# A change to a kernel

A Trainium2 kernel in raw Bass. Each change is traced through the code before it is run; then its result is given, and at the end why.

## The inputs

From the reference program:

~~~python
kernel_name = 'mk_decoder_preln_d1_seqx_r8_6d1da4'
~~~

The reference program's inputs, by name, type and shape:

~~~text
x: float32 [4, 512, 128]
ctx_1024: float32 [4, 77, 128]
mask_BxS2_ik0: int32 [4, 77]
L0_attn_Wq: float32 [128, 128]
L0_attn_bq: float32 [128]
L0_attn_Wk: float32 [128, 128]
L0_attn_bk: float32 [128]
L0_attn_Wv: float32 [128, 128]
L0_attn_bv: float32 [128]
L0_attn_Wo: float32 [128, 128]
L0_attn_bo: float32 [128]
L0_xattn_Wq: float32 [128, 128]
L0_xattn_bq: float32 [128]
L0_xattn_Wk: float32 [128, 128]
L0_xattn_bk: float32 [128]
L0_xattn_Wv: float32 [128, 128]
L0_xattn_bv: float32 [128]
L0_ffn_gate_weight: float32 [8, 128]
L0_ffn_w_gate: float32 [8, 64, 128]
L0_ffn_w_up: float32 [8, 64, 128]
L0_ffn_w_down: float32 [8, 128, 64]
L0_ffn_ws_gate: float32 [128, 128]
L0_ffn_ws_up: float32 [128, 128]
L0_ffn_ws_down: float32 [128, 128]
~~~

## The kernel

This version passes the check below. Parts that the changes do not touch are left out, as marked.

~~~python
import struct
from contextlib import ExitStack
import concourse.bass as bass
from concourse import mybir
ALU = mybir.AluOpType
ACT = mybir.ActivationFunctionType
AX_X = mybir.AxisListType.X
F32 = mybir.dt.float32
BF16 = mybir.dt.bfloat16
I32 = mybir.dt.int32
U32 = mybir.dt.uint32
P = 128
B = 4
N = 512
NT = N // P
H = 16
DK = P // H
NK = 77
E = 8
FC = 5
NPART = 3
QK = NPART * NPART * DK
ROWX = 96
KM = 96
KS = ROWX + NPART
KMX = ROWX + NPART
# ... lines 27 to 31 left out
START = 1
FAR = -1e30
MAX_TILES = [(qt, g, k) for qt, k in enumerate((4, 2, 1, 1)) for g in range(0, 4, k)]
NM = len(MAX_TILES)
XMAX_TILES = [(qt, h, n) for qt in range(NT) for h, n in ((0, 6), (6, 5), (11, 5))]
PIECES = ([[(g, 0, 0)] for g in range(4)]
          + [[(g, 1, 0), (g, 3, 384)] for g in range(4)]
          + [[(0, 2, 0), (1, 2, 256)], [(2, 2, 0), (3, 2, 256)]])
# ... lines 40 to 48 stand in the diff
def heads(half, e):
    return slice(8 * half + e, 8 * half + 8, 2)
def head(half, e, g):
    return 8 * half + 2 * g + e
def on_pool(t):
    return t % TPG in POOL_TILES
def set_tiles(s):
    return range(TPG * (s // 3) + SETS[s % 3][0], TPG * (s // 3) + SETS[s % 3][1])
# ... lines 57 to 60 left out
def first(b):
    return isinstance(b, int) and b == 0
BANK_USES = (4 + 4 * (NM + 1)) // 2
def front_uses(b):
    return 0 if first(b) else BANK_USES * b - 6
def max_uses(b, grp, last=False):
    if grp == 0:
        return BANK_USES * b + 2
    return BANK_USES * b + 8 + 6 * (grp - 1) + (2 if grp == 3 and not last else 0)
# ... lines 70 to 89 stand in the diff
            slot(i, s=b, c=None if first(b) else b - 1, last=last)
        for i in range(HEAD):
            slot(i, s=None if last else b + 1, c=b, e=None if first(b) else b - 1)
    for i in range(HEAD):
# ... lines 94 to 103 left out
def decoder_layer(nc, x, ctx_in, mask, wq, wk, wv, wo, wxq, wxk, wxv, bias_cols, bias_rows,
# ... lines 105 to 108 left out
    with ctx:
# ... lines 110 to 131 left out
        id_f = sb("id_f", [P, P])
        id_b = sb("id_b", [P, P], BF16)
        diag_f = sb("diag_f", [P, P])
        diag_b = sb("diag_b", [P, P], BF16)
        dec = sb("dec", [P, 3, N])
        sel_f = sb("sel_f", [P, 4, P])
        sel_b = sb("sel_b", [P, 4, P], BF16)
# ... lines 139 to 151 left out
        xn = sb("xn", [P, NT, P])
# ... lines 153 to 157 left out
        Qs = sb("Qs", [P, H, N], BF16)
        Ks = sb("Ks", [P, H, N], BF16)
        Vs = sb("Vs", [P, NT, H, 32])
        v_sb = sb("v_sb", [P, NT, P])
        mx = sb("mx", [P, NT, 4])
# ... lines 163 to 168 left out
        at = sb("at", [P, NT, P])
# ... lines 170 to 176 left out
        Kx = sb("Kx", [P, H, P], BF16)
        Vx = sb("Vx", [P, H, 32])
        statsx = sb("statsx", [P, NT, 6])
        mvx = sb("mvx", [P, NT, 2])
        vex = sb("vex", [P, NT])
        rstdx = sb("rstdx", [P, NT])
# ... lines 183 to 187 left out
        Qx = sb("Qx", [P, H, N], BF16)
# ... lines 189 to 193 left out
        Nx = sb("Nx", [P, 2, N])
        denx = sb("denx", [P, NT * 4, 2])
        atx = sb("atx", [P, NT, P])
        x2 = sb("x2", [P, NT, P])
# ... lines 198 to 207 left out
        comb_part = sb("comb_part", [P, NT, P // E, E], BF16)
        combT = sb("combT", [P, N], BF16)
        xe = sb("xe", [P, NT, P])
# ... lines 211 to 215 left out
        bank = [ctx.enter_context(nc.psum_tensor(f"bank{i}", [P, N], F32)) for i in range(8)]
        sc_bank = bank[0:2]
        mx_bank = bank[2:4]
        s_bank = bank[4]
        c_bank = bank[5:7]
        x_bank = bank[7]
# ... lines 222 to 229 left out
        s_ln = sem("s_ln")
# ... lines 231 to 233 left out
        s_tr = sem("s_tr")
# ... lines 235 to 237 left out
        stack_in = [sem("stack_in0"), sem("stack_in1")]
        max_ready = sem("max_ready")
        mb_free = [sem("mb_free0"), sem("mb_free1")]
        mx_split = sem("mx_split")
# ... lines 242 to 250 left out
        mask_rows = sem("mask_rows")
        ctx_in_s = sem("ctx_in_s")
        x_ln = sem("x_ln")
        x_rstd = sem("x_rstd")
        c_ready = sem("c_ready")
# ... lines 256 to 259 left out
        xk_in = sem("xk_in")
        xq_in = sem("xq_in")
# ... lines 262 to 264 left out
        xb_ready = sem("xb_ready")
        xb_free = sem("xb_free")
        x_norm = sem("x_norm")
        g_sig = sem("g_sig")
        g_step = sem("g_step")
        tanh_done = sem("tanh_done")
        gate_done = sem("gate_done")
# ... lines 272 to 282 left out
        def _(sp):
# ... lines 284 to 315 left out
            def stacks_in(b, half):
# ... lines 317 to 358 left out
            def x_max_rows(b):
                sp.wait_ge(xb_free, START + 8 * b + 1)
# ... lines 361 to 370 left out
            sp.wait_ge(mask_out, 16)
            def slot(i, s=None, c=None, e=None, last=False):
                if s is not None:
# ... lines 374 to 386 stand in the diff
                        stacks_in(s, 1)
                if c is not None:
                    if i == 1:
                        x_keys(c)
                    elif i == 3:
# ... lines 392 to 397 stand in the diff
            parts_out(0)
            stacks_in(0, 0)
            stacks_in(0, 1)
            s_max_rows(0, 0, False)
            batches(sp, slot)
            sp.wait_ge(y_out, START + 16 * B)
# ... lines 404 to 469 left out
        def _(act):
            act.wait_ge(w_in, 16 * N_W)
            def copy(dst, src, signal):
                act.activation(dst, src, ACT.Copy).then_inc(signal, 1)
            def s_front(b):
# ... lines 475 to 480 stand in the diff
                    act.wait_ge(s_split, START + 6 * b)
                    ps = mx_bank[1 - i]
                    act.activation(qk_f[:, i, :], ps[:, :], ACT.Identity, bias=bcol[:, i:i + 1])
                    act.activation(part[:, 0, :], ps[:, :], ACT.Identity, bias=bcol[:, i:i + 1])\
                       .then_inc(mb_free[1 - i], 1)
            def s_max_row(b, grp):
                act.wait_ge(mx_tr, START + 4 * b + grp + 1)
                act.wait_ge(max_row, START + 128 * b + 32 * grp)
                copy(mxT[:, :], mx_bank[1][0:NPART * 4, 0:N // 2].bitcast(BF16), mb_free[1])
            def s_exp(b, i, t):
                act.wait_ge(sc_ready, START + TILES * b + t + 1)
                act.wait_ge(pv_done, START + (max(i - 2, 0) if first(b) else SLOTS * b + i - 2))
                act.activation(Ps[:, t % TPG, :], sc_bank[t % 2][:, :], ACT.Exp, scale=SCALE)\
                   .then_inc(exp_done, 1)
            def s_out(b, half):
                act.wait_ge(pv_done, START + SLOTS * b + 6 * half + 6)
                if not first(b):
                    act.wait_ge(c_ready, START + c_written(b - 1, XMAX))
                copy(Nh[:, half, :], s_bank[:, :], sb_free)
# ... lines 500 to 516 stand in the diff
                   .then_inc(c_free[XQ % 2], 1)
            def c_max_row(b):
                act.wait_ge(xb_ready, START + 10 * b + 1)
                act.wait_ge(xmax_row, START + 32 * b)
                copy(mxxT[:, :], x_bank[0:NPART * H, 0:N // 2].bitcast(BF16), xb_free)
            def c_exp(b, t):
                u = XSCORE + t
                act.wait_ge(c_ready, START + c_written(b, u))
                act.wait_ge(xpv_done, START + 4 * b + max(t // 4 - 1, 0))
                act.activation(Px[:, t % 8, :], c_bank[u % 2][:, :], ACT.Exp, scale=SCALE)\
                   .then_inc(c_free[u % 2], 1)
            def c_out(b, half):
                act.wait_ge(xpv_done, START + 4 * b + 2 * half + 2)
                copy(Nx[:, half, :], x_bank[:, :], xb_free)
# ... lines 531 to 581 stand in the diff
        def _(dve):
            for stack in (Ks, Qx, Kx):
# ... lines 584 to 615 left out
            def norm_apply(src, m, r, dst, steps, at, scale_sem, scale_at):
# ... lines 617 to 622 left out
            def s_stats(b):
                dve.wait_ge(x_in, START + 16 * b + 16)
                norm_stats(xin, stats, mv, s_ln, 3 * b)
            def s_apply(b):
                dve.wait_ge(s_tr, START + b)
                norm_apply(xin, mv, rstd, xn, s_ln, 3 * b, s_rstd, 2 * b + 2)
            def s_front(b):
                n = front_uses(b)
                dve.wait_ge(scr_out, START + 48 * b)
                for i, part in ((0, q_part), (1, k_part)):
                    dve.wait_ge(mb_free[1 - i], START + n + 1 + i)
                    dve.tensor_tensor(qk_r[:, i, :], qk_f[:, i, :], part[:, 0, :], ALU.subtract)\
                       .then_inc(s_split, 1)
                for i, part in ((0, q_part), (1, k_part)):
                    dve.wait_ge(s_split, START + 6 * b + 1 + i)
                    dve.tensor_copy(part[:, 1, :], qk_r[:, i, :]).then_inc(s_split, 1)
                for i, part in ((0, q_part), (1, k_part)):
                    dve.wait_ge(s_split, START + 6 * b + 3 + i)
                    dve.tensor_tensor(part[:, 2, :], qk_r[:, i, :], part[:, 1, :], ALU.subtract)\
                       .then_inc(s_split, 1)
                dve.wait_ge(s_proj, START + 3 * b + 3)
# ... lines 644 to 661 stand in the diff
                    split(mx, mx_r, mx_part, mx_split, 16 * b + 4 * grp)
            def split(src, rest, part, steps, at):
                dve.tensor_copy(part[:, :, 0, :], src[:, :, :]).then_inc(steps, 1)
                dve.wait_ge(steps, START + at + 1)
                dve.tensor_tensor(rest[:, :, :], src[:, :, :], part[:, :, 0, :], ALU.subtract).then_inc(steps, 1)
                dve.wait_ge(steps, START + at + 2)
                dve.tensor_copy(part[:, :, 1, :], rest[:, :, :]).then_inc(steps, 1)
                dve.wait_ge(steps, START + at + 3)
                dve.tensor_tensor(part[:, :, 2, :], rest[:, :, :], part[:, :, 1, :], ALU.subtract)\
                   .then_inc(steps, 1)
            def s_decay(b, t):
                if not on_pool(t):
                    dve.wait_ge(exp_done, START + TILES * b + t + 1)
                    dve.tensor_tensor(Ps[:, t % TPG, :], Ps[:, t % TPG, :], dec[:, kind_of(t), :],
                                      ALU.mult).then_inc(dec_dve, 1)
            def normalise(b, half, ps, d, dst, ready, ready_at, steps, steps_at, free):
# ... lines 678 to 689 left out
            def s_tail(b, half):
                u = HALF[half]
                if half:
                    dve.wait_ge(c_free[HALF[0] % 2], START + c_uses(b, HALF[0]) + 1)
                normalise(b, half, c_bank[u % 2], den, at, c_ready, c_written(b, u), s_norm, 2 * b + half,
                          c_free[u % 2])
            def s_result(b):
                dve.wait_ge(c_ready, START + c_written(b, OUT_PROJ))
                dve.wait_ge(xb_done, START + b + 1)
                dve.wait_ge(x_norm, START + 3 * b)
                dve.tensor_tensor(x1[:, :, :], c_bank[OUT_PROJ % 2][:, :].rearrange("p (t d) -> p t d", d=P),
                                  xb[:, :, :], ALU.add).then_inc(c_free[OUT_PROJ % 2], 1)
            def c_keys(b):
# ... lines 703 to 715 left out
            def c_stats(b):
                dve.wait_ge(c_free[OUT_PROJ % 2], START + c_uses(b, OUT_PROJ) + 1)
                norm_stats(x1, statsx, mvx, x_ln, 6 * b)
            def c_apply(b):
                norm_apply(x1, mvx, rstdx, xn2, x_ln, 6 * b, x_rstd, 4 * b + 2)
            def c_front(b):
# ... lines 722 to 728 left out
            def c_max(b, n):
                qt, h, k = XMAX_TILES[n]
                u = XMAX + n
                dve.wait_ge(c_ready, START + c_written(b, u))
                dve.tensor_reduce(mxx[:, qt, h:h + k],
                                  c_bank[u % 2][:, 0:k * NK].rearrange("p (h k) -> p h k", k=NK),
                                  axis=AX_X, op=ALU.max, negate=True).then_inc(c_free[u % 2], 1)
            def c_max_split(b):
# ... lines 737 to 748 stand in the diff
                dve.wait_ge(x_norm, START + 3 * b + 3)
                norm_stats(x2, statsx, mvx, x_ln, 6 * b + 3)
            def routing(b):
                at = 12 * b
                dve.wait_ge(xb_free, START + 8 * b + 7)
                dve.tensor_scalar(sg[:, :, :], eg[:, :, :], 1.0, None, ALU.add).then_inc(g_step, 1)
                dve.wait_ge(g_step, START + at + 1)
                dve.reciprocal(eg[:, :, :], sg[:, :, :]).then_inc(g_step, 1)
                dve.wait_ge(g_step, START + at + 2)
# ... lines 758 to 760 left out
                last.then_inc(g_step, 1)
                dve.wait_ge(g_step, START + at + 3)
# ... lines 763 to 778 left out
                last.then_inc(g_step, 1)
                dve.wait_ge(g_step, START + at + 7)
                dve.tensor_tensor(comb_f[:, :, :], comb[:, 0], comb[:, 1], ALU.add).then_inc(g_step, 1)
                dve.wait_ge(g_step, START + at + 8)
                split(comb_f, comb_r, comb_part, g_step, at + 8)
            def expert(b, c):
                dve.wait_ge(tanh_done, START + FC * b + c + 1)
                dve.scalar_tensor_tensor(ga[:, :], th[:, :], 1.0, c_bank[0][:, :],
                                         ALU.add, ALU.mult).then_inc(c_free[0], 1)
                dve.wait_ge(c_ready, START + e_written(b, c, 1))
# ... lines 789 to 794 stand in the diff
                    dve.tensor_tensor(hm[:, c, :], hm[:, c, :], x_bank[:, :], ALU.mult)\
                       .then_inc(gate_done, 1)
            def result(b):
                dve.wait_ge(down_done, START + b + 1)
                dve.wait_ge(y_out, START + 16 * b)
# ... lines 800 to 862 stand in the diff
                mm(mx_bank[0][:, :], w_sb[:, WK, :], xnT[:, :]).then_inc(s_proj, 1)
                pe.wait_ge(mb_free[1], START + n + 1)
# ... lines 865 to 886 stand in the diff
                for t in range(NT):
                    ins = pe.transpose(mx_bank[1][:, P // 2 * t:P // 2 * (t + 1)].bitcast(BF16),
                                       mx_part[:, t].rearrange("p i h -> p (i h)"), id_b[:, :])
                ins.then_inc(mx_tr, 1)
            def s_scores(b, t):
                half, e = GROUPS[t // TPG]
# ... lines 893 to 904 left out
            def s_values(b, s):
                half, e = GROUPS[s // 3]
# ... lines 907 to 919 left out
            def c_use(b, u):
                pe.wait_ge(c_free[u % 2], START + c_uses(b, u))
                return c_bank[u % 2]
            def s_tail(b, half):
                pe.wait_ge(sb_free, START + 2 * b + 1 + half)
                ps = c_use(b, HALF[half])
                for t in range(NT):
                    last = pe.transpose(ps[:, P * t:P * t + P], Nh[:, half, P * t:P * t + P], id_f[:, :])
                last.then_inc(c_ready, 1)
            def s_at(b):
                pe.wait_ge(c_free[HALF[1] % 2], START + c_uses(b, HALF[1]) + 1)
                ps = c_use(b, AT)
                for t in range(NT):
                    last = pe.transpose(ps[:, P * t:P * t + P], at[:, t, :], id_f[:, :])
                last.then_inc(c_ready, 1)
            def s_out_proj(b):
                pe.wait_ge(c_free[AT % 2], START + c_uses(b, AT) + 1)
                ps = c_use(b, OUT_PROJ)
# ... lines 938 to 970 stand in the diff
                for t in range(NT):
                    last = pe.transpose(x_bank[:, P // 2 * t:P // 2 * (t + 1)].bitcast(BF16),
                                        mxx_part[:, t].rearrange("p i h -> p (i h)"), id_b[:, :])
                last.then_inc(xb_ready, 1)
            def c_score(b, t):
                if t == 0:
                    pe.wait_ge(xmax_row, START + 32 * b + 32)
                h = head(t // 8, t // 4 % 2, t % 4)
                ps = c_use(b, XSCORE + t)
                mm(ps[:, :], Kx[0:KSX, h, :], Qx[0:KSX, h, :]).then_inc(c_ready, 1)
            def c_values(b, v):
                for k in range(2):
                    pe.wait_ge(c_free[k], START + c_uses(b, XSCORE + 4 * v) + 2)
                if v % 2 == 0:
                    pe.wait_ge(xb_free, START + 8 * b + 1 + v // 2)
                for g in range(4):
# ... lines 987 to 1004 stand in the diff
                last.then_inc(xb_ready, 1)
            def expert(b, c):
# ... lines 1007 to 1025 stand in the diff
                for t in range(NT):
                    for c in range(FC):
                        last = mm(x_bank[:, P * t:P * t + P], hm[:, c, P * t:P * t + P], wd_sb[:, c, :],
                                  start=c == 0, stop=c == FC - 1)
                last.then_inc(down_done, 1)
            pe.wait_ge(w_in, 16 * N_W)
            pe.wait_ge(mask_in, 48)
# ... lines 1033 to 1092 stand in the diff
    import concourse.bacc as bacc
    from concourse.bass_utils import run_bass_kernel_spmd as run
    a = {k: np.ascontiguousarray(v) for k, v in inputs.items()}
# ... lines 1096 to 1125 left out
~~~

## The check

Each version is built for the chip and then run in the instruction-level simulator with its race detector on. The run must end, and the outputs must be finite and agree with the reference within bounds. A version can fail by a data race, a semaphore race, a deadlock, NaN or inf, wrong values, a read of memory that it has not written, or a refusal by the build. The simulator fills memory that was never written with NaN and refuses most reads of bytes that still belong to an earlier tile.

## Change 1, to the kernel above

~~~diff
--- before.py
+++ after.py
@@ -40,9 +40,12 @@
 SETS = [(0, 4), (4, 8), (8, 10)]
 GROUPS = [(half, e) for half in range(2) for e in range(2)]
 SLOTS = 3 * len(GROUPS)
-HEAD = SLOTS // 4
-X_SCORES = {7: (0,), 8: (1, 2), 9: (3,)}
-EXPERTS = {1: (0, 1), 2: (2, 3, 4)}
+STEPS = 4
+HEAD = SLOTS // 3
+X_MAX = {(4, 3): (0, 1), (5, 1): (2, 3), (5, 2): (4, 5), (5, 3): (6, 7), (6, 0): (8, 9), (6, 1): (10, 11)}
+X_SCORES = {(7, 2): (0,), (7, 3): (1,), (8, 0): (2, 3), (8, 1): (4, 5), (8, 2): (6, 7), (8, 3): (8, 9),
+            (9, 0): (10,), (9, 1): (11,), (9, 2): (12,), (9, 3): (13,), (10, 0): (14,), (10, 1): (15,)}
+X_VALUES = {(8, 2): 0, (9, 0): 1, (9, 3): 2, (10, 3): 3}
 TPG = len(PIECES)
 TILES = TPG * len(GROUPS)
 POOL_TILES = (0, 3, 5, 8)
@@ -70,20 +73,33 @@
 C_USES = 36
 CT, KV, AT, OUT_PROJ, XNT, XQ, XMAX, XSCORE = 1, 2, 4, 5, 6, 7, 8, 20
 HALF = (0, 3)
+BETWEEN = (4, 6, 6, 7, 7)
 def pairs_before(b, u):
-    return 0 if first(b) else 0 if u < 5 else 2 if u == 5 else FC
+    return 0 if first(b) else sum(n <= u for n in BETWEEN)
 def c_uses(b, u):
     return (0 if first(b) else (C_USES // 2 + FC) * b - FC) + u // 2 + pairs_before(b, u)
 def c_written(b, u):
     return (0 if first(b) else (C_USES + 2 * FC) * b - 2 * FC) + u + 2 * pairs_before(b, u) + 1
 def between(b, c):
-    return 0 if isinstance(b, int) and b == B - 1 else 5 if c < 2 else 6
+    return 0 if isinstance(b, int) and b == B - 1 else BETWEEN[c]
 def e_uses(b, c, k):
     return (C_USES // 2 + FC) * (b + 1) - FC + (between(b, c) + 1 - k) // 2 + c
 def e_written(b, c, k):
     return (C_USES + 2 * FC) * (b + 1) - 2 * FC + between(b, c) + 2 * c + k + 1
-def max_part(i):
-    return (range(0, NM // 2), range(NM // 2, NM), range(0))[i % 3]
+def s_tiles(i, j):
+    tiles = set_tiles(i)
+    return tiles[j:j + 1] if i % 3 < 2 else tiles if j == 0 else ()
+def maxima(i, j):
+    if i % 3 < 2:
+        return (3 + 4 * (i % 3) + j,)
+    if i == 5:
+        return range(3) if j == 3 else ()
+    return (j - 1,) if j else ()
+def max_group(s, i):
+    grp = i // 3 + 1 + (i % 3 == 2)
+    return s + grp // 4, grp % 4
+def max_stage(i, last):
+    return not (last and i >= SLOTS - 4)
 def batches(engine, slot):
     def body(b, last=False):
         for i in range(HEAD, SLOTS):
@@ -374,13 +390,11 @@
                     if i % 3 == 2 and not (last and i == 11):
                         s_max_rows(s + (i == 11), (i // 3 + 1) % 4, last)
                     if not last:
-                        if i == 3:
+                        if i == 4:
                             load_x(s + 1)
-                        elif i == 5:
+                        elif i == 6:
                             parts_out(s + 1)
-                        elif i == 6:
-                            stacks_in(s + 1, 0)
-                    if i == 11:
+                    if i == 10:
                         load_ctx(s)
                         mask_row(s)
                     elif i == 0 and not first(s):
@@ -392,6 +406,8 @@
                         x_queries(c)
                     elif i == 6:
                         x_max_rows(c)
+                if s is not None and not last and i == 6:
+                    stacks_in(s + 1, 0)
                 if e is not None and i == HEAD - 1:
                     store_y(e)
             load_x(0)
@@ -475,6 +491,7 @@
                 act.wait_ge(s_tr, START + b + 1)
                 act.wait_ge(s_proj, START + 3 * b)
                 copy(xnT[:, :], mx_bank[0][:, :], mb_free[0])
+            def s_queries_keys(b):
                 for i, part in ((0, q_part), (1, k_part)):
                     act.wait_ge(s_proj, START + 3 * b + 1 + i)
                     act.wait_ge(scr_out, START + 48 * b)
@@ -500,17 +517,19 @@
             def s_at(b):
                 act.wait_ge(c_ready, START + c_written(b, AT))
                 copy(atT[:, :], c_bank[AT % 2][:, :], c_free[AT % 2])
-            def c_keys(b):
+            def c_context(b):
                 act.wait_ge(c_ready, START + c_written(b, CT))
                 copy(cT[:, :], c_bank[CT % 2][:, 0:NK], c_free[CT % 2])
+            def c_keys(b):
                 act.wait_ge(c_ready, START + c_written(b, KV))
                 act.wait_ge(xscr_out, START + 48 * b)
                 act.activation(kx_f[:, :], c_bank[KV % 2][:, 0:NK], ACT.Identity, bias=bcol[:, 3:4])
                 act.activation(kx_part[:, 0, :], c_bank[KV % 2][:, 0:NK], ACT.Identity, bias=bcol[:, 3:4])\
                    .then_inc(kx_ready, 1)
-            def c_front(b):
+            def c_norm(b):
                 act.wait_ge(c_ready, START + c_written(b, XNT))
                 copy(xn2T[:, :], c_bank[XNT % 2][:, :], c_free[XNT % 2])
+            def c_queries(b):
                 act.wait_ge(c_ready, START + c_written(b, XQ))
                 act.activation(qx_f[:, :], c_bank[XQ % 2][:, :], ACT.Identity, bias=bcol[:, 2:3])
                 act.activation(qx_part[:, 0, :], c_bank[XQ % 2][:, :], ACT.Identity, bias=bcol[:, 2:3])\
@@ -531,51 +550,70 @@
             def experts_in(b):
                 act.wait_ge(xb_ready, START + 10 * b + 4)
                 copy(xeT[:, :], x_bank[:, :], xb_free)
+            def logits(b):
                 act.wait_ge(xb_ready, START + 10 * b + 5)
                 act.activation(eg[:, :, :], x_bank[:, 0:NT * E].rearrange("p (t e) -> p t e", e=E),
                                ACT.Exp, scale=-1.0).then_inc(xb_free, 1)
             def expert(b, c):
                 act.wait_ge(c_ready, START + e_written(b, c, 0))
                 act.activation(th[:, :], c_bank[0][:, :], ACT.Tanh, scale=0.5).then_inc(tanh_done, 1)
-                if c == 0:
-                    act.wait_ge(xb_ready, START + 10 * b + 6)
-                    copy(combT[0:NPART * E, :], x_bank[0:NPART * E, 0:N // 2].bitcast(BF16), xb_free)
+            def weights(b):
+                act.wait_ge(xb_ready, START + 10 * b + 6)
+                copy(combT[0:NPART * E, :], x_bank[0:NPART * E, 0:N // 2].bitcast(BF16), xb_free)
             def slot(i, s=None, c=None, e=None, last=False):
-                if s is not None and i % 3 == 2 and not (last and i == 11):
-                    s_max_row(s + (i == 11), (i // 3 + 1) % 4)
-                if c is not None:
-                    if i == 6:
-                        c_max_row(c)
-                    elif i == 9:
-                        c_out(c, 0)
-                s_tiles = [] if s is None else list(set_tiles(i))
-                c_tiles = [] if c is None else [4 * x + j for x in X_SCORES.get(i, ()) for j in range(4)]
-                for j in range(max(len(s_tiles), len(c_tiles))):
-                    if j < len(s_tiles):
-                        s_exp(s, i, s_tiles[j])
-                    if j < len(c_tiles):
-                        c_exp(c, c_tiles[j])
-                if s is not None:
-                    if i == 6:
-                        s_out(s, 0)
-                    elif i == 5 and not last:
-                        s_front(s + 1)
-                if c is not None:
-                    if i == 0:
-                        s_out(c, 1)
-                        c_keys(c)
-                    elif i == 1:
-                        s_at(c)
-                    elif i == 3:
-                        c_front(c)
-                    elif i == 10:
-                        c_out(c, 1)
-                if e is not None:
-                    if i == 0:
-                        experts_in(e)
-                    for k in EXPERTS.get(i, ()):
-                        expert(e, k)
+                for j in range(STEPS):
+                    at = (i, j)
+                    if s is not None:
+                        for t in s_tiles(i, j):
+                            s_exp(s, i, t)
+                        if i % 3 == 2 and j == 0 and not (last and i == 11):
+                            s_max_row(s + (i == 11), (i // 3 + 1) % 4)
+                        if at == (6, 2):
+                            s_out(s, 0)
+                        elif not last:
+                            if at == (5, 1):
+                                s_front(s + 1)
+                            elif at == (5, 2):
+                                s_queries_keys(s + 1)
+                    if c is not None:
+                        for t in X_SCORES.get(at, ()):
+                            c_exp(c, t)
+                        if at == (0, 2):
+                            s_out(c, 1)
+                            c_context(c)
+                        elif at == (0, 3):
+                            c_keys(c)
+                        elif at == (1, 1):
+                            s_at(c)
+                        elif at == (2, 3):
+                            c_norm(c)
+                        elif at == (3, 1):
+                            c_queries(c)
+                        elif at == (6, 3):
+                            c_max_row(c)
+                        elif at == (9, 1):
+                            c_out(c, 0)
+                        elif at == (10, 3):
+                            c_out(c, 1)
+                    if e is not None:
+                        if at == (0, 1):
+                            experts_in(e)
+                        elif at == (0, 3):
+                            logits(e)
+                        elif at == (1, 0):
+                            expert(e, 0)
+                        elif at == (1, 2):
+                            weights(e)
+                        elif at == (2, 0):
+                            expert(e, 1)
+                        elif at == (2, 1):
+                            expert(e, 2)
+                        elif at == (2, 3):
+                            expert(e, 3)
+                        elif at == (3, 0):
+                            expert(e, 4)
             s_front(0)
+            s_queries_keys(0)
             s_max_row(0, 0)
             batches(act, slot)
         @block.vector
@@ -644,18 +682,17 @@
                 dve.wait_ge(v_in, START + b)
                 dve.tensor_copy(v_sb[:, :, :], mx_bank[1][:, :].rearrange("p (t d) -> p t d", d=P))\
                    .then_inc(mb_free[1], 1)
-            def s_max(b, grp, part, last):
+            def s_max(b, grp, n, last):
                 base = max_uses(b, grp, last)
-                for n in part:
-                    qt, g, k = MAX_TILES[n]
-                    dve.wait_ge(max_ready, START + 4 * NM * b + NM * grp + n + 1)
-                    if n == 0:
-                        dve.wait_ge(mx_split, START + 16 * b + 4 * grp)
-                    w = P * (qt + 1)
-                    dve.tensor_reduce(mx[:, qt, g:g + k],
-                                      mx_bank[n % 2][:, 0:k * w].rearrange("p (h k) -> p h k", k=w),
-                                      axis=AX_X, op=ALU.max, negate=True).then_inc(mb_free[n % 2], 1)
-                if NM - 1 in part:
+                qt, g, k = MAX_TILES[n]
+                dve.wait_ge(max_ready, START + 4 * NM * b + NM * grp + n + 1)
+                if n == 0:
+                    dve.wait_ge(mx_split, START + 16 * b + 4 * grp)
+                w = P * (qt + 1)
+                dve.tensor_reduce(mx[:, qt, g:g + k],
+                                  mx_bank[n % 2][:, 0:k * w].rearrange("p (h k) -> p h k", k=w),
+                                  axis=AX_X, op=ALU.max, negate=True).then_inc(mb_free[n % 2], 1)
+                if n == NM - 1:
                     dve.wait_ge(mb_free[0], START + base + (NM + 1) // 2)
                     dve.wait_ge(mb_free[1], START + base + NM // 2)
                     dve.wait_ge(mx_tr, START + 4 * b + grp)
@@ -737,12 +774,12 @@
                 for k in range(2):
                     dve.wait_ge(c_free[k], START + c_uses(b, XSCORE))
                 split(mxx, mxx_r, mxx_part, xmx_split, 4 * b)
-            def c_tail(b):
-                for half in range(2):
-                    if half:
-                        dve.wait_ge(xb_free, START + 8 * b + 4)
-                    normalise(b, half, x_bank, denx, atx, xb_ready, 10 * b + 2 + half, x_norm,
-                              3 * b + half, xb_free)
+            def c_tail(b, half):
+                if half:
+                    dve.wait_ge(xb_free, START + 8 * b + 4)
+                normalise(b, half, x_bank, denx, atx, xb_ready, 10 * b + 2 + half, x_norm,
+                          3 * b + half, xb_free)
+            def c_result(b):
                 dve.wait_ge(xb_free, START + 8 * b + 5)
                 dve.wait_ge(y_ready, START + b)
                 dve.tensor_tensor(x2[:, :, :], x1[:, :, :], atx[:, :, :], ALU.add).then_inc(x_norm, 1)
@@ -789,6 +826,7 @@
                 dve.wait_ge(c_free[0], START + e_uses(b, c, 0) + 1)
                 dve.scalar_tensor_tensor(hm[:, c, :], ga[:, :], 0.5, c_bank[1][:, :],
                                          ALU.mult, ALU.mult).then_inc(c_free[1], 1)
+            def expert_weight(b, c):
                 if c < FC - 1:
                     dve.wait_ge(xb_ready, START + 10 * b + 7 + c)
                     dve.wait_ge(c_free[1], START + e_uses(b, c, 1) + 1)
@@ -800,63 +838,91 @@
                 dve.tensor_tensor(yo[:, :, :], x_bank[:, :].rearrange("p (t d) -> p t d", d=P), x2[:, :, :],
                                   ALU.add).then_inc(y_ready, 1)
             def slot(i, s=None, c=None, e=None, last=False):
-                tiles = [] if s is None else list(set_tiles(i))
-                maxima = [] if s is None or last and i > 8 else list(max_part(i))
-                for j in range(max(len(tiles) + 1, len(maxima))):
-                    if j < len(maxima):
-                        s_max(s + (i > 8), (i // 3 + 1) % 4, maxima[j:j + 1], last)
-                    if 0 < j <= len(tiles):
-                        s_decay(s, tiles[j - 1])
-                if c is not None and i == 5:
-                    for n in range(len(XMAX_TILES)):
-                        c_max(c, n)
-                    c_max_split(c)
-                if s is not None and not last:
-                    if i == 4:
-                        s_stats(s + 1)
-                        s_apply(s + 1)
-                    elif i == 5:
-                        s_front(s + 1)
-                if c is not None:
-                    if i == 0:
-                        s_tail(c, 0)
-                        c_keys(c)
-                    elif i == 1:
-                        s_tail(c, 1)
-                    elif i == 2:
-                        s_result(c)
-                        c_stats(c)
-                    elif i == 3:
-                        c_apply(c)
-                        c_front(c)
-                    elif i == 11:
-                        c_tail(c)
-                if e is not None:
-                    if i == 0:
-                        norm_apply(x2, mvx, rstdx, xe, x_ln, 6 * e + 3, x_rstd, 4 * e + 4)
-                        routing(e)
-                    for k in EXPERTS.get(i, ()):
-                        expert(e, k)
-                    if i == HEAD - 1:
-                        result(e)
+                for j in range(STEPS):
+                    at = (i, j)
+                    if s is not None:
+                        if max_stage(i, last):
+                            for n in maxima(i, j):
+                                s_max(*max_group(s, i), n, last)
+                        if j:
+                            for t in s_tiles(i, j - 1):
+                                s_decay(s, t)
+                        if j == STEPS - 1:
+                            for t in s_tiles(i, j):
+                                s_decay(s, t)
+                        if not last:
+                            if at == (4, 3):
+                                s_stats(s + 1)
+                            elif at == (5, 0):
+                                s_apply(s + 1)
+                            elif at == (5, 2):
+                                s_front(s + 1)
+                    if c is not None:
+                        for n in X_MAX.get(at, ()):
+                            c_max(c, n)
+                        if at == (0, 1):
+                            s_tail(c, 0)
+                        elif at == (0, 3):
+                            c_keys(c)
+                        elif at == (1, 0):
+                            s_tail(c, 1)
+                        elif at == (2, 0):
+                            s_result(c)
+                            c_stats(c)
+                        elif at == (2, 2):
+                            c_apply(c)
+                        elif at == (3, 2):
+                            c_front(c)
+                        elif at == (6, 1):
+                            c_max_split(c)
+                        elif at == (11, 0):
+                            c_tail(c, 0)
+                        elif at == (11, 2):
+                            c_tail(c, 1)
+                            c_result(c)
+                    if e is not None:
+                        if at == (0, 0):
+                            norm_apply(x2, mvx, rstdx, xe, x_ln, 6 * e + 3, x_rstd, 4 * e + 4)
+                        elif at == (0, 3):
+                            routing(e)
+                        elif at == (1, 1):
+                            expert(e, 0)
+                        elif at == (1, 3):
+                            expert_weight(e, 0)
+                        elif at == (2, 1):
+                            expert(e, 1)
+                            expert_weight(e, 1)
+                        elif at == (2, 2):
+                            expert(e, 2)
+                            expert_weight(e, 2)
+                        elif at == (3, 0):
+                            expert(e, 3)
+                            expert_weight(e, 3)
+                        elif at == (3, 1):
+                            expert(e, 4)
+                        elif at == (3, 3):
+                            result(e)
             s_stats(0)
             s_apply(0)
             s_front(0)
-            s_max(0, 0, range(NM), False)
+            for n in range(NM):
+                s_max(0, 0, n, False)
+            for n in range(3):
+                s_max(0, 1, n, False)
             batches(dve, slot)
         @block.tensor
         def _(pe):
             def mm(dst, lhsT, rhs, start=True, stop=True):
                 return pe.matmul(dst, lhsT, rhs, start=start, stop=stop, skip_group_check=True)
-            def s_front(b, part):
+            def s_front(b):
                 n = front_uses(b)
-                if part == 0:
-                    pe.wait_ge(s_ln, START + 3 * b + 3)
-                    pe.wait_ge(mb_free[0], START + n)
-                    for t in range(NT):
-                        last = pe.transpose(mx_bank[0][:, P * t:P * t + P], xn[:, t, :], id_f[:, :])
-                    last.then_inc(s_tr, 1)
-                    return
+                pe.wait_ge(s_ln, START + 3 * b + 3)
+                pe.wait_ge(mb_free[0], START + n)
+                for t in range(NT):
+                    last = pe.transpose(mx_bank[0][:, P * t:P * t + P], xn[:, t, :], id_f[:, :])
+                last.then_inc(s_tr, 1)
+            def s_project(b):
+                n = front_uses(b)
                 pe.wait_ge(mb_free[0], START + n + 1)
                 pe.wait_ge(mb_free[1], START + n)
                 mm(mx_bank[1][:, :], w_sb[:, WQ, :], xnT[:, :]).then_inc(s_proj, 1)
@@ -865,22 +931,20 @@
                 for t in range(NT):
                     last = mm(mx_bank[1][:, P * t:P * t + P], xnT[:, P * t:P * t + P], w_sb[:, WV, :])
                 last.then_inc(s_proj, 1)
-            def s_max(b, grp, part, last):
+            def s_max(b, grp, n, last):
                 half, e = GROUPS[grp]
-                base = max_uses(b, grp, last)
-                for n in part:
-                    qt, g0, k = MAX_TILES[n]
-                    w = P * (qt + 1)
-                    if n == 0:
-                        pe.wait_ge(stack_in[half], START + 96 * b + 96)
-                    pe.wait_ge(mb_free[n % 2], START + base + n // 2)
-                    for i in range(k):
-                        h = head(half, e, g0 + i)
-                        mm(mx_bank[n % 2][:, w * i:w * i + w], Qs[0:KM, h, P * qt:P * qt + P],
-                           Ks[0:KM, h, 0:w], stop=False)
-                        ins = mm(mx_bank[n % 2][:, w * i + w - P:w * i + w], id_b[:, :], diag_b[:, :],
-                                 start=False)
-                    ins.then_inc(max_ready, 1)
+                qt, g0, k = MAX_TILES[n]
+                w = P * (qt + 1)
+                if n == 0:
+                    pe.wait_ge(stack_in[half], START + 96 * b + 96)
+                pe.wait_ge(mb_free[n % 2], START + max_uses(b, grp, last) + n // 2)
+                for i in range(k):
+                    h = head(half, e, g0 + i)
+                    mm(mx_bank[n % 2][:, w * i:w * i + w], Qs[0:KM, h, P * qt:P * qt + P],
+                       Ks[0:KM, h, 0:w], stop=False)
+                    ins = mm(mx_bank[n % 2][:, w * i + w - P:w * i + w], id_b[:, :], diag_b[:, :],
+                             start=False)
+                ins.then_inc(max_ready, 1)
             def s_max_turn(b, grp, last):
                 pe.wait_ge(mx_split, START + 16 * b + 4 * grp + 4)
                 pe.wait_ge(mb_free[1], START + max_uses(b, grp, last) + NM // 2)
@@ -938,33 +1002,36 @@
                 for t in range(NT):
                     last = mm(ps[:, P * t:P * t + P], atT[:, P * t:P * t + P], w_sb[:, WO, :])
                 last.then_inc(c_ready, 1)
-            def c_keys(b):
+            def c_context(b):
                 ps = c_use(b, CT)
                 pe.wait_ge(ctx_in_s, START + 16 * b + 16)
                 pe.transpose(ps[:, 0:NK], cin[:, :], id_f[0:NK, 0:NK]).then_inc(c_ready, 1)
+            def c_keys(b):
                 pe.wait_ge(c_free[CT % 2], START + c_uses(b, CT) + 1)
                 ps = c_use(b, KV)
                 mm(ps[:, 0:NK], w_sb[:, WXK, :], cT[:, :])
                 mm(ps[0:NK, P:2 * P], cT[:, :], w_sb[:, WXV, :]).then_inc(c_ready, 1)
-            def c_front(b):
+            def c_norm(b):
                 pe.wait_ge(x_ln, START + 6 * b + 3)
                 ps = c_use(b, XNT)
                 for t in range(NT):
                     last = pe.transpose(ps[:, P * t:P * t + P], xn2[:, t, :], id_f[:, :])
                 last.then_inc(c_ready, 1)
+            def c_queries(b):
                 pe.wait_ge(c_free[XNT % 2], START + c_uses(b, XNT) + 1)
                 ps = c_use(b, XQ)
                 mm(ps[:, :], w_sb[:, WXQ, :], xn2T[:, :]).then_inc(c_ready, 1)
-            def c_max(b):
-                pe.wait_ge(xk_in, START + 48 * b + 48)
-                pe.wait_ge(mask_rows, START + 48 * b + 48)
-                pe.wait_ge(xq_in, START + 48 * b + 48)
-                for n, (qt, h0, k) in enumerate(XMAX_TILES):
-                    ps = c_use(b, XMAX + n)
-                    for i in range(k):
-                        last = mm(ps[:, NK * i:NK * i + NK], Qx[0:KMX, h0 + i, P * qt:P * qt + P],
-                                  Kx[0:KMX, h0 + i, 0:NK])
-                    last.then_inc(c_ready, 1)
+            def c_max(b, n):
+                if n == 0:
+                    pe.wait_ge(xk_in, START + 48 * b + 48)
+                    pe.wait_ge(mask_rows, START + 48 * b + 48)
+                    pe.wait_ge(xq_in, START + 48 * b + 48)
+                qt, h0, k = XMAX_TILES[n]
+                ps = c_use(b, XMAX + n)
+                for i in range(k):
+                    last = mm(ps[:, NK * i:NK * i + NK], Qx[0:KMX, h0 + i, P * qt:P * qt + P],
+                              Kx[0:KMX, h0 + i, 0:NK])
+                last.then_inc(c_ready, 1)
             def c_max_turn(b):
                 pe.wait_ge(xmx_split, START + 4 * b + 4)
                 pe.wait_ge(y_ready, START + b)
@@ -987,18 +1054,18 @@
                     last = mm(x_bank[32 * g:32 * g + 32, :], Vx[:, head(v // 2, v % 2, g), :],
                               Px[:, 4 * (v % 2) + g, :], start=v % 2 == 0, stop=v % 2 == 1)
                 last.then_inc(xpv_done, 1)
-            def c_tail(b):
-                for half in range(2):
-                    pe.wait_ge(xb_free, START + 8 * b + 3 + half)
-                    for t in range(NT):
-                        last = pe.transpose(x_bank[:, P * t:P * t + P], Nx[:, half, P * t:P * t + P], id_f[:, :])
-                    last.then_inc(xb_ready, 1)
+            def c_tail(b, half):
+                pe.wait_ge(xb_free, START + 8 * b + 3 + half)
+                for t in range(NT):
+                    last = pe.transpose(x_bank[:, P * t:P * t + P], Nx[:, half, P * t:P * t + P], id_f[:, :])
+                last.then_inc(xb_ready, 1)
             def experts_in(b):
                 pe.wait_ge(x_ln, START + 6 * b + 6)
                 pe.wait_ge(xb_free, START + 8 * b + 5)
                 for t in range(NT):
                     last = pe.transpose(x_bank[:, P * t:P * t + P], xe[:, t, :], id_f[:, :])
                 last.then_inc(xb_ready, 1)
+            def logits(b):
                 pe.wait_ge(xb_free, START + 8 * b + 6)
                 for t in range(NT):
                     last = mm(x_bank[:, E * t:E * t + E], xeT[:, P * t:P * t + P], gate_sb[:, :])
@@ -1007,19 +1074,19 @@
                 for k, w in enumerate((wg_sb, wu_sb)):
                     pe.wait_ge(c_free[k], START + e_uses(b, c, k))
                     mm(c_bank[k][:, :], w[:, P * c:P * c + P], xeT[:, :]).then_inc(c_ready, 1)
-                if c == 0:
-                    pe.wait_ge(g_step, START + 12 * b + 12)
-                    pe.wait_ge(xb_free, START + 8 * b + 7)
-                    for t in range(NT):
-                        last = pe.transpose(x_bank[:, P // 2 * t:P // 2 * (t + 1)].bitcast(BF16),
-                                            comb_part[:, t].rearrange("p i e -> p (i e)"), id_b[:, :])
-                    last.then_inc(xb_ready, 1)
-                if c < FC - 1:
-                    if c:
-                        pe.wait_ge(gate_done, START + 4 * b + c)
-                    else:
-                        pe.wait_ge(xb_free, START + 8 * b + 8)
-                    mm(x_bank[:, :], sel_b[:, c, :], combT[:, :]).then_inc(xb_ready, 1)
+            def weights(b):
+                pe.wait_ge(g_step, START + 12 * b + 12)
+                pe.wait_ge(xb_free, START + 8 * b + 7)
+                for t in range(NT):
+                    last = pe.transpose(x_bank[:, P // 2 * t:P // 2 * (t + 1)].bitcast(BF16),
+                                        comb_part[:, t].rearrange("p i e -> p (i e)"), id_b[:, :])
+                last.then_inc(xb_ready, 1)
+            def expert_weight(b, c):
+                if c:
+                    pe.wait_ge(gate_done, START + 4 * b + c)
+                else:
+                    pe.wait_ge(xb_free, START + 8 * b + 8)
+                mm(x_bank[:, :], sel_b[:, c, :], combT[:, :]).then_inc(xb_ready, 1)
             def experts_out(b):
                 pe.wait_ge(gate_done, START + 4 * b + 4)
                 pe.wait_ge(c_free[1], START + e_uses(b, FC - 1, 1) + 1)
@@ -1033,60 +1100,84 @@
             pe.wait_ge(preset, 3)
             pe.wait_ge(set_up, 1)
             def slot(i, s=None, c=None, e=None, last=False):
-                tiles = [] if s is None else list(set_tiles(i))
-                maxima = [] if s is None or last and i > 8 else list(max_part(i))
-                if s is not None and i % 3 == 2 and not (last and i == 11):
-                    s_max_turn(s + (i == 11), (i // 3 + 1) % 4, last)
-                if c is not None and i == 6:
-                    c_max_turn(c)
-                c_sets = () if c is None else X_SCORES.get(i, ())
-                c_tiles = [4 * x + j for x in c_sets for j in range(4)]
-                if c is not None and i in (9, 10):
-                    c_values(c, i - 7)
-                for j in range(max(len(maxima), len(tiles), len(c_tiles), 3)):
-                    if j < len(tiles):
-                        s_scores(s, tiles[j])
-                    if j < len(maxima):
-                        s_max(s + (i > 8), (i // 3 + 1) % 4, maxima[j:j + 1], last)
-                    if j < len(c_tiles):
-                        c_score(c, c_tiles[j])
-                    if j == 1:
-                        if i == 0 and c is not None:
+                for j in range(STEPS):
+                    at = (i, j)
+                    if s is not None:
+                        for t in s_tiles(i, j):
+                            s_scores(s, t)
+                        if i and j == (1 if i % 3 < 2 else 0):
+                            s_values(s, i - 1)
+                        if i % 3 == 2 and j == 0 and not (last and i == 11):
+                            s_max_turn(s + (i == 11), (i // 3 + 1) % 4, last)
+                        if not last:
+                            if at == (5, 1):
+                                s_front(s + 1)
+                            elif at == (5, 2):
+                                s_project(s + 1)
+                        if max_stage(i, last):
+                            for n in maxima(i, j):
+                                s_max(*max_group(s, i), n, last)
+                    if c is not None:
+                        for n in X_MAX.get(at, ()):
+                            c_max(c, n)
+                        if at in X_VALUES:
+                            c_values(c, X_VALUES[at])
+                        for t in X_SCORES.get(at, ()):
+                            c_score(c, t)
+                        if at == (0, 0):
+                            s_tail(c, 0)
+                        elif at == (0, 1):
                             s_values(c, SLOTS - 1)
-                        elif i and s is not None:
-                            s_values(s, i - 1)
-                    if c is not None and i == 8 and j in (3, 7):
-                        c_values(c, j // 4)
-                if s is not None and not last and i == 5:
-                    s_front(s + 1, 0)
-                if c is not None and i == 5:
-                    c_max(c)
-                if s is not None and not last and i == 5:
-                    s_front(s + 1, 1)
-                if c is not None:
-                    if i == 0:
-                        s_tail(c, 0)
-                        c_keys(c)
-                    elif i == 1:
-                        s_tail(c, 1)
-                        s_at(c)
-                    elif i == 2:
-                        s_out_proj(c)
-                    elif i == 3:
-                        c_front(c)
-                    elif i == 11:
-                        c_tail(c)
-                if e is not None:
-                    if i == 0:
-                        experts_in(e)
-                    for k in EXPERTS.get(i, ()):
-                        expert(e, k)
-                    if i == HEAD - 1:
-                        experts_out(e)
-            s_front(0, 0)
-            s_front(0, 1)
-            s_max(0, 0, range(NM), False)
+                            c_context(c)
+                        elif at == (0, 2):
+                            c_keys(c)
+                        elif at == (0, 3):
+                            s_tail(c, 1)
+                        elif at == (1, 1):
+                            s_at(c)
+                        elif at == (1, 3):
+                            s_out_proj(c)
+                        elif at == (2, 3):
+                            c_norm(c)
+                        elif at == (3, 1):
+                            c_queries(c)
+                        elif at == (6, 3):
+                            c_max_turn(c)
+                        elif at == (11, 0):
+                            c_tail(c, 0)
+                        elif at == (11, 2):
+                            c_tail(c, 1)
+                    if e is not None:
+                        if at == (0, 0):
+                            experts_in(e)
+                        elif at == (0, 2):
+                            logits(e)
+                        elif at == (1, 0):
+                            expert(e, 0)
+                        elif at == (1, 2):
+                            weights(e)
+                        elif at == (1, 3):
+                            expert_weight(e, 0)
+                        elif at == (2, 0):
+                            expert(e, 1)
+                            expert_weight(e, 1)
+                        elif at == (2, 1):
+                            expert(e, 2)
+                            expert_weight(e, 2)
+                        elif at == (2, 3):
+                            expert(e, 3)
+                            expert_weight(e, 3)
+                        elif at == (3, 0):
+                            expert(e, 4)
+                        elif at == (3, 2):
+                            experts_out(e)
+            s_front(0)
+            s_project(0)
+            for n in range(NM):
+                s_max(0, 0, n, False)
             s_max_turn(0, 0, False)
+            for n in range(3):
+                s_max(0, 1, n, False)
             batches(pe, slot)
 def kernel(**inputs):
     import numpy as np
~~~

### Trace

1. Hunks in order.
- Constants: `HEAD` goes from 3 to 4. `STEPS`, `X_MAX`, `X_VALUES` are new, `X_SCORES` is now keyed by (slot, step); `EXPERTS` is gone.
- `BETWEEN`, `pairs_before` and `between` alter counts on `c_free` and `c_ready`. `s_tiles`, `maxima`, `max_group` and `max_stage` replace `max_part`.
- SP: `load_x` moves to slot 4, `parts_out` to 6, `stacks_in(s+1,0)` behind `x_max_rows`, `load_ctx`/`mask_row` to 10.
- ACT, DVE, PE: functions are split and reissued by (slot, step); PSUM banks `mx_bank`, `c_bank`, `x_bank`, `sc_bank`.
- Prologue: group 1 maxima 0..2 added on DVE and PE.

2. Do the `c_bank` counts match PE order? PE order: (0,0) u0, (0,1) u1, (0,2) u2, (0,3) u3, (1,0) e0, (1,1) u4, (1,3) u5, (2,0) e1, (2,1) e2, (2,3) u6 then e3 (the c block precedes the e block), (3,0) e4, (3,1) u7. Uses before e0..e4 are 4,6,6,7,7, which is `BETWEEN`. `pairs_before`: u4→1, u5→1, u6→3, u7→5. With base zero, `c_uses(6)`=3+3=6: u0,u2,u4,e0,e1,e2. `c_uses(7)`=3+5=8: u1,u3,u5,e0..e4. `e_uses(3,k=0)`=4+3=7 and `e_uses(4,k=1)`=3+4=7. All agree. For b=B-1, `between` is 0, and experts follow all c work.

3. Are all 11 maxima of each group issued once? NM=1+2+4+4=11. Slot 11 or 2 gives 0,1,2; slots 0/3 give 3..6; slots 1/4 give 7..10. `max_group`: slots 0,1→1; 2,3,4→2; 5,6,7→3; 8,9,10→(s+1,0); 11→(s+1,1). Group 1 of batch 0 takes 0..2 from the prologue on both PE and DVE. In the last batch slots 8..11 are skipped, and groups 0 and 1 of s+1 are the only work there.

4. `mx_bank` counts: BANK_USES=26. Group 2 ends at 26b+20, `front_uses(b+1)`=26b+20, and group 3 starts at 26b+22. PE slot 5 issues the turn at j=0, front at 1, projection at 2, group 3 at 3: same order. Last batch: no front, base 26b+20, and slots 5..8 carry `last`. Slot 3 is now in the head with `last` false, but only group 3 depends on it, so nothing shifts.

5. Slot 0 as a possible cycle. PE `s_values(c,11)` (0,1) → ACT `s_out(c,1)` (0,2) → PE `s_tail(c,1)` (0,3). PE `c_keys` (0,2) needs u1 freed by ACT (0,2) and u0 freed by DVE (0,1). PE `logits` (0,2) needs ACT `experts_in` (0,1). DVE `routing` (0,3) needs ACT `logits` (0,3), behind ACT `c_keys`, which needs PE (0,2). Every edge runs forward or stays within a step in program order.

6. Slots 1 to 3. PE e0's second matmul wants `c_free[1]` at 2: u3 from DVE `s_tail(c,1)` (1,0). `s_at` wants `c_free[0]` at 3: DVE expert 0 (1,1), after ACT tanh (1,0). `s_out_proj` wants `c_free[1]` at 3, same expert. e1 wants 4: `s_result` (2,0). e2 wants e1 freed at DVE (2,1), which first takes maximum 0; PE issues that before e2. u6 wants e2 freed by DVE (2,2), after `c_apply`. e3 wants u6 freed by ACT `c_norm` (2,3), placed before `expert(e,3)`. e4 wants DVE (3,0). u7 wants e4 from DVE (3,1). No cycle among these three engines.

7. `x_bank`: `xb_ready` is turn 1, tails 2,3, experts_in 4, logits 5, weights 6, expert_weight 7..10. Overwriting between weights is held by `gate_done` 4b+c; DVE gives weight 0 at (1,3) before PE needs it at (2,0), and weight 1 at (2,1) before PE (2,1)'s weight 2. `c_max_turn` keeps `y_ready`.

8. Slot 5 and the cross maxima. `c_max` 0,1 at (4,3), then pairs to (6,1); PE and DVE share `X_MAX`. Each PE pair waits on the preceding frees. DVE `s_front` (5,2) precedes its maxima 4,5; PE `s_project` also precedes them, and ACT reads Q,K at (5,2). The split at DVE (6,1) precedes the turn at PE (6,3).

9. Cross scores: tiles 0..15 appear once. `c_values` 0 at (8,2) needs exps 0..3, issued by (8,0). Value 1 at (9,0) needs 4..7, by (8,2). Value 2 at (9,3) needs 8..11, by (9,1), and `c_out(c,0)` at (9,1). Value 3 at (10,3) needs 12..15, by (10,1). `c_exp` 8 at (8,3) waits for `xpv_done` 1, from (8,2); 12 at (9,2) for 2, from (9,0). `Px` reuse is guarded.

10. Self-attention tiles: set 2 scores both tiles at j=0; DVE decays at j=1. For sets of four, DVE comes to tiles 2 and 3 of the set at j=3 and decays those that are not in `POOL_TILES`. PE `s_values(s,i-1)` comes after those. `s_out(s,0)` at (6,2) follows `s_values(5)` at (6,1) and precedes set 6 at (7,1).

11. SP. Slot 6: `parts_out` needs DVE (5,2); `x_max_rows` needs ACT (6,3); then `stacks_in(s+1,0)`, first needed at PE (8,1). Half 0 scores end in slot 5. `store_y` in slot 3 needs DVE (3,3), and `load_x` follows in slot 4 for DVE (4,3). No loop back.

12. Does `mask_row(s)` in slot 10 overwrite bytes that `c_score` of batch s-1 reads until (10,1)? Formerly scores ended in slot 9 and SP had passed slot 11's `s_max_rows` first. The body of `mask_row` is left out, so its own waits cannot be read; this stays a possible race. `load_ctx` writes `cin`, last read at (0,1), long before.

13. The GpSimd program is left out too. DVE now applies norms at (0,0) and (2,2), while PE stops in (0,0) and (2,3) for them. If that engine computed `x_rstd` behind a decay of a later tile, there would be a cycle; if in the slot of the statistics, none. The printed lines do not show which.

14. Names: `at` in `slot` is local, so the `at` buffer in `s_tail` and `s_at` is untouched. Slicing a range gives a range. No operand changes shape or engine.

15. Weighing: every printed count and order closes. The riskiest access is expert 3's write of `c_bank[0]` right after XNT, closed by `pe.wait_ge(c_free[k], START + e_uses(b, c, k))` with value 7. What remains rests on unseen bodies: a race at `mask_row`, or a deadlock through GpSimd. The forecast is a pass.

Verdict before the run: it passes the check (chance of passing: 69 in 100).

### Result

The version passed the check.

## Why change 1 passed

A near version deadlocked:

~~~text
DeadlockException: Deadlock detected!
simulate(): machine quiescent with 31 timeline(s) still parked — deadlock:
  core 0 I-185: parked on SemWait { wait: SyncWait { sync_type: semaphore, id: 113, ant_name: Some("s_split"), wait_mode: sem_ge_imm, wait_value: Some(13), wait_reg: None }, receive_overhead_ns: 0 }
  core 0 I-1875: parked on SemWait { wait: SyncWait { sync_type: semaphore, id: 117, ant_name: Some("max_ready"), wait_mode: sem_ge_imm, wait_value: Some(36), wait_reg: None }, receive_overhead_ns: 7 }
[cut]
~~~

From that version to this one:

~~~diff
--- before.py
+++ after.py
@@ -856,5 +856,5 @@
                             elif at == (5, 0):
                                 s_apply(s + 1)
-                            elif at == (5, 3):
+                            elif at == (5, 2):
                                 s_front(s + 1)
                     if c is not None:
~~~

The fragile place is slot 5 on the Vector engine. There `s_front(s + 1)` and the first three maxima of group 3 share `mx_bank`. PE issues the front at (5,1), `s_project` at (5,2) and maxima 0..2 at (5,3). The V projection sits in `mx_bank[1]`. Only the `tensor_copy` to `v_sb` inside DVE's `s_front` frees it, through `mb_free[1]`.

For batch 0, group 3, maximum 1, PE waits for `mb_free[1]` at START + `max_uses` = 1 + 22 = 23, which includes that copy. With `elif at == (5, 2)`, DVE has issued the copy before it waits for any group 3 maximum.

With (5,3), the maxima block comes first in the same step. Maximum 0 gets through, because ACT frees `mx_bank[0]`. DVE then waits for maximum 1 at `max_ready` 1 + 33 + 1 + 1 = 36, exactly the parked I-1875. PE cannot write it until the V copy behind that wait has run. The `s_split` wait for 13 = 1 + 6 + 6 is likely SP's `parts_out(1)`, waiting for six splits that DVE never starts.

The deciding rule comes from the code's waits and the message, with the Trainium skill's statement that the VectorE queue is strict FIFO.

The trace in hindsight. The forecast was right. Step 4 came nearest: it recounted `max_uses` and the PE order of front, projection and group 3. It did not set DVE's V copy against DVE's own group 3 maxima, which is the order that decides the case. Step 8 placed DVE's `s_front` at (5,2), but compared it only with the cross maxima 4 and 5. Step 15 named another access as the riskiest.

Steps 12 and 13 rested on left-out bodies, `mask_row` and the GpSimd program. The pass settles both for the simulator: no race and no deadlock was reported in the passing version. Nothing about the chip follows from that.

To carry over. When stages that share PSUM banks are re-slotted, compare the producer's order with the freeing engine's own order inside each step. A copy that frees a bank must be issued before that engine waits for the bank's next contents.
